# A change to a kernel

A Trainium2 kernel in Tile for eight cores. Each change is traced through the code before it is run; then its result is given, and at the end why.

## The inputs

From the reference program:

~~~python
kernel_name = 'mk_perceiver_d1_seqx_r2_d4f21a'
~~~

The reference program's inputs, by name, type and shape, before any split over the cores:

~~~text
x: bfloat16 [1, 512, 512]
ctx_768: bfloat16 [1, 8192, 384]
L0_xattn_Wq: bfloat16 [512, 512]
L0_xattn_bq: bfloat16 [512]
L0_xattn_Wk: bfloat16 [384, 512]
L0_xattn_bk: bfloat16 [512]
L0_xattn_Wv: bfloat16 [384, 512]
L0_xattn_bv: bfloat16 [512]
L0_xattn_Wo: bfloat16 [512, 512]
L0_xattn_bo: bfloat16 [512]
L0_attn_Wq: bfloat16 [512, 512]
L0_attn_Wk: bfloat16 [512, 512]
L0_attn_Wv: bfloat16 [512, 512]
L0_attn_Wo: bfloat16 [512, 512]
L0_ffn_gate_w: bfloat16 [512, 8]
L0_ffn_gate_b: bfloat16 [8]
L0_ffn_w1: bfloat16 [8, 512, 2048]
L0_ffn_b1: bfloat16 [8, 2048]
L0_ffn_w2: bfloat16 [8, 2048, 512]
L0_ffn_b2: bfloat16 [8, 512]
~~~

## The kernel

This version passes the check below. Parts that the changes do not touch are left out, as marked.

~~~python
import contextlib
import numpy as np
import ml_dtypes
import concourse.bass as bass
from concourse import mybir
F32 = mybir.dt.float32
BF = mybir.dt.bfloat16
U32 = mybir.dt.uint32
I32 = mybir.dt.int32
ACT = mybir.ActivationFunctionType
ALU = mybir.AluOpType
CORES = ("core_a", "core_b", "hbm")
RG = [list(range(8))]
EPS = 1e-5
# ... lines 15 to 25 stand in the diff
        "x": (None, CORES, None),
# ... lines 27 to 31 left out
def kernel(tc, ins, outs):
# ... lines 33 to 35 left out
    pid = nc.sync.partition_id()
# ... lines 37 to 49 left out
    percore_d = nc.inline_tensor(percore_np, name="percore_f32")
    ident32_d = nc.inline_tensor(np.eye(128, dtype=np.float32), name="ident_f32")
# ... lines 52 to 58 left out
    tab_d = nc.inline_tensor(tab_np.astype(ml_dtypes.bfloat16), name="tab_bf")
# ... lines 60 to 65 left out
    ):
        early = contextlib.ExitStack()
        ppool = early.enter_context(tc.sbuf_pool(name="pp", bufs=NPB))
        ep = early.enter_context(tc.sbuf_pool(name="early", bufs=1))
# ... lines 70 to 92 stand in the diff
        ident = identt[:]
# ... lines 94 to 105 left out
        V = ap.tile([128, 8, 16, 33], BF, name="V", tag="bigA")
        nc.gpsimd.memset(V[:, :, :, 32:33], 1.0)
        def rstd(out, var, P):
            tmp = ap.tile(list(out.shape), F32, name="ln" + out.tensor.name)
            nc.scalar.activation(out=tmp[:], in_=var, func=ACT.Ln, bias=epst[0:P, :])
# ... lines 111 to 117 stand in the diff
        WvT = wp.tile([128, 4, 64], BF, name="WvT")
# ... lines 119 to 129 left out
        units = []
# ... lines 131 to 133 left out
        NU = len(units)
        with tc.manual_schedule(engines={mybir.EngineType.PE, mybir.EngineType.SP}):
# ... lines 136 to 265 stand in the diff
                        dst, w = WqkT[:].rearrange("p a b -> p (a b)"), 512
                    elif kind == "v":
                        nc.tensor.transpose(sb[:, j * 64:(j + 1) * 64], Wv2[:, j * 128:(j + 1) * 128], ident[0:64, 0:64])
                        dst, w = WvT[:].rearrange("p a b -> p (a b)"), 256
# ... lines 270 to 278 stand in the diff
            q15 = ap.tile([64, 8, 64], BF, name="q15")
# ... lines 280 to 292 stand in the diff
                    nc.tensor.matmul(S[:, i * 512:(i + 1) * 512], lhsT=kk[r:r + 32, kt * 128:(kt + 1) * 128], rhs=qq.rearrange("p r (q t) -> p t (r q)", t=4), start=True, stop=True)
                P = ppool.tile([128, 1536], BF, tag="P", name="P")
                n = len(uu) * 512
                nc.scalar.activation(out=P[:, 0:n], in_=S[:, 0:n], func=ACT.Exp, scale=SCALE)
                Pb[u] = P
            def emit_PV(u):
                g, uu = units[u]
                h0, nh = groups[g]
                first = u == 0 or units[u - 1][0] != g
                if first:
                    Ob[g] = psO.tile([128, 512], F32, tag="O", name="O")
                Ov = Ob[g][:, 0:4 * nh * 33].rearrange("p (t h d) -> p t h d", t=4, h=nh)
                P = Pb.pop(u)
                for i, (kt, h) in enumerate(uu):
                    for t in range(4):
                        nc.tensor.matmul(Ov[:, t, h - h0, :], lhsT=P[:, i * 512 + t * 128:i * 512 + (t + 1) * 128], rhs=V[:, kt, h, :], start=(first and i == 0 and t == 0), stop=(kt == 7), skip_group_check=True)
                if u == NU - 1 or units[u + 1][0] != g:
                    send(g)
            recs = {}
            def send(g):
# ... lines 313 to 315 left out
                rec = ap.tile([128, 4 * nh * 33], BF, name=f"rec{g}")
                with tc.collective(replica_groups=RG, shared_outs=[rec[:]], sems=1) as cc:
                    (rsem,) = cc.sems
# ... lines 319 to 324 stand in the diff
                recv = recs[g][:].rearrange("p (t f) -> p t f", t=4)
                s = psp()
                for t in range(4):
                    nc.tensor.matmul(s[0:64, 0:nh * 33], lhsT=sel[:, t, :], rhs=recv[:, t, :], start=(t == 0), stop=(t == 3))
                sv = s[0:64, 0:nh * 33].rearrange("p (h d) -> p h d", h=nh)
                rl = rl_all[:, h0:h0 + nh, :]
                nc.vector.reciprocal(out=rl, in_=sv[:, :, 32:33])
                at = ap.tile([64, nh, 32], BF, name=f"at{g}")
                nc.vector.tensor_tensor(out=at[:], in0=sv[:, :, 0:32], in1=rl.broadcast_to([64, nh, 32]), op=ALU.mult)
                ats[g] = at
            def red2(g):
                h0, nh = groups[g]
                s2b = psp()[:].bitcast(BF)
                nc.tensor.transpose(s2b[0:nh * 32, 0:64], ats[g][:].rearrange("p h d -> p (h d)"), ident[0:64, 0:64])
                a = ap.tile([nh * 32, 64], BF, name=f"aT{g}")
                nc.vector.tensor_copy(out=a[:], in_=s2b[0:nh * 32, 0:64])
                aTs[g] = a
            def red3(g, a=None):
                a = a if a is not None else aTs[g][:]
                s = psp()
                for c in range(4):
                    nc.tensor.matmul(s[:, c * 64:(c + 1) * 64], lhsT=Wo[:, g, c * 128:(c + 1) * 128], rhs=a, start=(c == 0), stop=True, skip_group_check=True)
                nc.vector.tensor_tensor(out=xT[:], in0=xT[:], in1=s[:, 0:256].rearrange("p (c q) -> p c q", c=4), op=ALU.add)
            def xinit():
                sb = psp()[:].bitcast(BF)
# ... lines 350 to 380 stand in the diff
                return psT.tile([128, 512], F32, tag="T", name="T")
            blk = {0: (0, 0), 1: (1, 0), 3: (1, 384), 2: (2, 0)}
            SS = [[], []]
            def bias_mm(i, tab, first):
                for j in (0, 1, 3, 2):
                    n = 512 - 128 * j
                    b, c0 = blk[j]
# ... lines 388 to 397 stand in the diff
            def ln2_gather(x1T):
                sq1 = ap.tile([128, 4, 64], F32, name="sq1")
                nc.scalar.activation(out=sq1[:], in_=x1T[:], func=ACT.Square)
                mu = psO.tile([128, 512], F32, tag="O", name="O")
                for c in range(4):
                    nc.tensor.matmul(mu[:, 0:64], lhsT=onesm[:], rhs=x1T[:, c, :], start=(c == 0), stop=(c == 3))
                e2 = psp()
                for c in range(4):
                    nc.tensor.matmul(e2[:, 0:64], lhsT=onesm[:], rhs=sq1[:, c, :], start=(c == 0), stop=(c == 3))
                mu1 = ap.tile([128, 64], F32, name="mu1")
# ... lines 408 to 417 stand in the diff
                nc.vector.tensor_tensor(out=h2T[:], in0=xc[:], in1=rs2[:].unsqueeze(1).broadcast_to([128, 4, 64]), op=ALU.mult)
                H2 = ap.tile([128, 4, 8, 64], BF, name="H2")
                with tc.collective(replica_groups=RG, shared_outs=[H2[:]], sems=1) as cc:
                    (rsem,) = cc.sems
                    inc = cc.remote_dma_broadcast_einops(H2[:], h2T[:], remote_sem=rsem, repeat="R p c f -> S p c R f")
                    cc.wait_inc(rsem, inc, acquire=[H2[:]])
# ... lines 424 to 427 left out
                bank = [psO.tile([128, 512], F32, tag="O", name="O"), psp()]
# ... lines 429 to 439 left out
                s = psO.tile([128, 512], F32, tag="O", name="O")
# ... lines 441 to 444 left out
            def attn_out(a2, x1T):
                A2 = ap.tile([64, 8, 64], BF, name="A2")
                with tc.collective(replica_groups=RG, shared_outs=[A2[:]], sems=1) as cc:
                    (rsem,) = cc.sems
# ... lines 449 to 454 stand in the diff
                    nc.tensor.transpose(sb[:, c * 64:(c + 1) * 64], A2f[:, c * 128:(c + 1) * 128], ident[0:64, 0:64])
# ... lines 456 to 464 left out
            def gate(x2T, dispatch):
# ... lines 466 to 470 left out
                G = psO.tile([128, 512], F32, tag="O", name="O")
# ... lines 472 to 483 left out
                msq3 = ap.tile([64, 1], F32, name="msq3")
                nc.vector.tensor_tensor(out=msq3[:], in0=mu3, in1=mu3, op=ALU.mult)
# ... lines 486 to 492 stand in the diff
                nc.vector.scalar_tensor_tensor(lg[:], lg[:], rs3[:], gb[:], op0=ALU.mult, op1=ALU.add)
                m8 = ap.tile([64, 8], F32, name="m8")
                i8 = ap.tile([64, 8], U32, name="i8")
                nc.vector.max(m8[:], lg[:])
                nm = ap.tile([64, 1], F32, name="nm")
                nc.vector.tensor_scalar(nm[:], m8[:, 0:1], -1.0, None, op0=ALU.mult)
                nc.vector.max_index(i8[:], m8[:], lg[:])
                ex8 = ap.tile([64, 8], F32, name="ex8")
                sm = ap.tile([64, 1], F32, name="sm")
                nc.scalar.activation(out=ex8[:], in_=m8[:], func=ACT.Exp, bias=nm[:], accum_out=sm[:])
# ... lines 503 to 509 stand in the diff
                nc.vector.tensor_scalar(oneE[:], iota8, es[:], None, op0=ALU.is_equal)
# ... lines 511 to 536 left out
            def finish(x2p):
                FIN = [ap.tile([64, 8, 256], BF, name=f"FIN{n}") for n in range(2)]
# ... lines 539 to 541 left out
                with tc.collective(replica_groups=RG, shared_outs=[FIN[0][:], FIN[1][:]], sems=2) as cc:
                    inc = [cc.remote_dma_broadcast_einops(FIN[n][:], fin[n][:], remote_sem=cc.sems[n], repeat="R p f -> S p R f") for n in range(2)]
                    for n in range(2):
# ... lines 545 to 555 stand in the diff
                nc.tensor.matmul(s[0:32, 64:128], lhsT=recv[:, t, 32:33].broadcast_to([128, 32]), rhs=sel[:, t, :], start=(t == 0), stop=(t == 3), skip_group_check=True)
            for t in range(4):
                nc.tensor.matmul(s[0:32, 0:64], lhsT=recv[:, t, 0:32], rhs=sel[:, t, :], start=False, stop=(t == 3), skip_group_check=True)
            rl5 = ap.tile([32, 64], F32, name="rl5")
# ... lines 560 to 570 stand in the diff
                    b, c0 = blk[j]
# ... lines 572 to 574 left out
            for i in range(2):
                P = ppool.tile([128, 1536], BF, tag="P", name="P")
# ... lines 577 to 582 stand in the diff
                    nb = (t % 4) * 66
# ... lines 584 to 596 left out
            DB = [psO.tile([128, 512], F32, tag="O", name="O"), psp()]
# ... lines 598 to 603 left out
            with tc.collective(replica_groups=RG, shared_outs=[XS[:]], sems=1) as cc:
                inc0 = cc.remote_dma_broadcast_einops(XS[:].rearrange("p r c k -> p r (c k)"), xd[:].rearrange("p s c k -> p s (c k)"), remote_sem=cc.sems[0], rearrange="R p S f -> S p R f")
                cc.wait_inc(cc.sems[0], inc0, acquire=[XS[:]])
# ... lines 607 to 620 left out
            Dv = D[:].rearrange("q (j t p) -> q t j p", j=4, t=4)
# ... lines 622 to 633 stand in the diff
            nc.tensor.transpose(sb[0:8, 256:320], oneE[:], ident[0:64, 0:64])
            OH = ap.tile([128, 4, 64], BF, name="OH")
# ... lines 636 to 644 stand in the diff
# ... lines 645 to 663 left out
            ycc_cm = tc.collective(replica_groups=RG, shared_outs=[YRt[0][:], YRt[1][:]], sems=2)
            ycc = ycc_cm.__enter__()
            def ysend(k):
                inc = ycc.remote_dma_broadcast_einops(YRt[k][:], Yt[k][:], remote_sem=ycc.sems[k], rearrange="R (S p) f -> S (R p) f")
                ycc.wait_inc(ycc.sems[k], inc, acquire=[YRt[k][:]])
# ... lines 669 to 678 left out
            for n in range(2):
# ... lines 680 to 684 left out
                else:
# ... lines 686 to 701 stand in the diff
        with tc.If(v > 0):
            U = fbp.tile([64, 8, 16, 32], BF, name="U", tag="fbA")
            UR = fbp.tile([64, 8, 16, 32], BF, name="UR", tag="fbB")
# ... lines 705 to 727 left out
            for h in range(16):
                m, r0 = h // 4, 32 * (h % 4)
                for r in range(8):
                    Sc = fbp.tile([64, 1024], F32, name="Sc")
                    n2 = fbp.tile([64, 2], F32, name="n2")
# ... lines 733 to 739 stand in the diff
# ... lines 740 to 748 left out
            ns = fbp.tile([64, 1], F32, name="ns")
# ... lines 750 to 754 left out
            NS = fbp.tile([64, 8, 1], F32, name="NS")
            with tc.collective(replica_groups=RG, shared_outs=[NS[:]], sems=1) as cc:
                inc = cc.remote_dma_broadcast_einops(NS[:], nsb[:], remote_sem=cc.sems[0], repeat="R p f -> S p R f")
                cc.wait_inc(cc.sems[0], inc, acquire=[NS[:]])
# ... lines 759 to 770 left out
            with tc.collective(replica_groups=RG, shared_outs=[UR[:], mlr[:]], sems=2) as cc:
                inc1 = cc.remote_dma_broadcast_einops(mlr[:].rearrange("p r h d -> p r (h d)"), ml[:].rearrange("p r h d -> p r (h d)"), remote_sem=cc.sems[1], rearrange="R p S f -> S p R f")
                inc = cc.remote_dma_broadcast_einops(UR[:].rearrange("p r h d -> p r (h d)"), U[:].rearrange("p r h d -> p r (h d)"), remote_sem=cc.sems[0], rearrange="R p S f -> S p R f")
                cc.wait_inc(cc.sems[0], inc, acquire=[UR[:]])
                cc.wait_inc(cc.sems[1], inc1, acquire=[mlr[:]])
# ... lines 776 to 840 left out
            with tc.collective(replica_groups=RG, shared_outs=[XG[:], ES[:]], sems=2) as cc:
                inc0 = cc.remote_dma_broadcast_einops(XG[:], xsT[:], remote_sem=cc.sems[0], repeat="R p c f -> S p c R f")
# ... lines 843 to 871 left out
~~~

## The check

Each version is built for the chip and then run in the instruction-level simulator with its race detector on. The run must end, and the outputs must be finite and agree with the reference within bounds. A version can fail by a data race, a semaphore race, a deadlock, NaN or inf, wrong values, a read of memory that it has not written, or a refusal by the build. The simulator fills memory that was never written with NaN and refuses most reads of bytes that still belong to an earlier tile. Tile gives a tile its slot at its first write; tiles of one tag take their slots in the order in which the code first writes them, while other ready work may be reordered; a deadlock over slots is found when the kernel is built.

## Change 1, to the kernel above

~~~diff
--- before.py
+++ after.py
@@ -15,11 +15,14 @@
 SCALE = 32 ** -0.5
 CLAMP = 10000.0
 NEG = -1.0e30
-SELF_SHIFT = -36.0
+SELF_SHIFT = -44.0
 RL_LO, RL_HI = 1e-34, 1e30
 NPB = 5
-NDUM = 34
-ND1, ND2, ND3 = 4, 6, 4
+NDUM = 22
+ND3 = 4
+WARM0 = 12
+STEP = 1.3
+WE = (2, 0, 2, 2, 2, 6, 2, 6, 4, 7)
 KBIG, KSMALL = 48, 16
 def input_shard_spec():
     return {
@@ -70,23 +73,25 @@
         psS_cm = tc.psum_pool(name="psS", bufs=2)
         psS = psS_cm.__enter__()
         nc.scalar.preload_act_table_set("natural_log_exp_and_others")
+        brows = wp.tile([12, 128], BF, name="brows")
+        for k, n in enumerate(("L0_xattn_bq", "L0_xattn_bk", "L0_xattn_bo")):
+            nc.scalar.dma_start(out=brows[4 * k:4 * k + 4, :], in_=ins[n].rearrange("(m p) -> m p", p=128))
         def ps3():
             return psS.tile([128, 1536], F32, tag="S", name="S")
         def psp():
             return psP.tile([128, 512], F32, tag="P", name="Pb")
         xown = wp.tile([64, 512], BF, name="xown")
         nc.sync.dma_start(out=xown[:], in_=x_d[0])
-        brows = wp.tile([12, 128], BF, name="brows")
-        nc.scalar.dma_start(out=brows[0:4, :], in_=ins["L0_xattn_bq"].rearrange("(m p) -> m p", p=128))
-        nc.sync.dma_start(out=brows[4:8, :], in_=ins["L0_xattn_bk"].rearrange("(m p) -> m p", p=128))
-        nc.sync.dma_start(out=brows[8:12, :], in_=ins["L0_xattn_bo"].rearrange("(m p) -> m p", p=128))
-        Wq = ep.tile([128, 4, 512], BF, name="Wq")
-        nc.sync.dma_start(out=Wq[:], in_=ins["L0_xattn_Wq"].rearrange("(c p) n -> p c n", p=128))
         C = ep.tile([128, 8, 384], BF, name="C")
         cv = ins["ctx_768"][0].rearrange("(p t) d -> p t d", t=8)
         nc.sync.dma_start(out=C[:, 0:4, :], in_=cv[:, 0:4, :])
+        Wq = ep.tile([128, 4, 512], BF, name="Wq")
+        wqv = ins["L0_xattn_Wq"].rearrange("(c p) n -> p c n", p=128)
+        nc.sync.dma_start(out=Wq[:, :, 0:256], in_=wqv[:, :, 0:256])
         Wk = ep.tile([128, 3, 512], BF, name="Wk")
-        nc.sync.dma_start(out=Wk[:], in_=ins["L0_xattn_Wk"].rearrange("(c p) n -> p c n", p=128))
+        wkv = ins["L0_xattn_Wk"].rearrange("(c p) n -> p c n", p=128)
+        nc.sync.dma_start(out=Wk[:, :, 0:256], in_=wkv[:, :, 0:256])
+        nc.sync.dma_start(out=C[:, 4:8, :], in_=cv[:, 4:8, :])
         identt = wp.tile([128, 128], BF, name="identt")
         nc.gpsimd.memset(identt[:], 0.0)
         nc.gpsimd.affine_select(out=identt[:], in_=identt[:], pattern=[[1, 128]], compare_op=ALU.not_equal, fill=1.0, base=0, channel_multiplier=-1)
@@ -111,7 +116,10 @@
             nc.scalar.activation(out=out, in_=tmp[:], func=ACT.Exp, scale=-0.5)
         PEE = {mybir.EngineType.PE}
         bcol = wp.tile([128, 28], F32, name="bcol")
-        QT = ap.tile([128, 4, 8, 64], BF, name="QT")
+        QT0 = ap.tile([128, 8, 64], BF, name="QT0")
+        QTr = ap.tile([128, 3, 8, 64], BF, name="QTr")
+        def qt(m):
+            return QT0 if m == 0 else QTr[:, m - 1]
         ctxT = ep.tile([128, 3, 1024], BF, name="ctxT", tag="bigB")
         kT = [ap.tile([128, 1024], BF, name=f"kT{m}") for m in range(4)]
         WqkT = wp.tile([128, 4, 128], BF, name="WqkT")
@@ -136,130 +144,147 @@
             dm = ps3()
             for _ in range(NDUM):
                 nc.tensor.matmul(dm[:, 0:128], lhsT=ident, rhs=ident, start=True, stop=True)
-            pt = psO.tile([128, 512], F32, tag="O", name="O")
-            ptb = pt[:].bitcast(BF)
-            nc.tensor.transpose(ptb[:, 0:12], brows[:], ident[0:12, 0:12])
-            nc.vector.tensor_copy(out=bcol[:, 0:12], in_=ptb[:, 0:12])
-            s = psp()
+            ctx0 = [psp(), ps3(), ps3()]
+            def ctx_t0(c):
+                for k in range(4):
+                    nc.tensor.transpose(ctx0[c][:, 0:512].bitcast(BF)[:, k * 128:(k + 1) * 128], C[:, k, c * 128:(c + 1) * 128], ident)
+                (nc.scalar.copy if c == 1 else nc.vector.tensor_copy)(out=ctxT[:, c, 0:512], in_=ctx0[c][:, 0:512].bitcast(BF)[:, 0:512])
+            ctx_t0(0)
+            s = psO.tile([128, 512], F32, tag="O", name="O")
             sb = s[:].bitcast(BF)
             for c in range(4):
                 nc.tensor.transpose(sb[:, c * 64:(c + 1) * 64], xn[:, c * 128:(c + 1) * 128], ident[0:64, 0:64])
             xnT = ap.tile([128, 256], BF, name="xnT")
             nc.vector.tensor_copy(out=xnT[:], in_=sb[:, 0:256])
+            ctx_t0(1)
+            ctx_t0(2)
             s = psO.tile([128, 512], F32, tag="O", name="O")
-            for m in range(4):
-                for c in range(4):
-                    nc.tensor.matmul(s[:, m * 64:(m + 1) * 64], lhsT=Wq[:, c, m * 128:(m + 1) * 128], rhs=xnT[:, c * 64:(c + 1) * 64], start=(m == 0 and c == 0), stop=(c == 3), skip_group_check=True)
-            qown = ap.tile([128, 4, 64], BF, name="qown")
-            nc.vector.tensor_tensor(out=qown[:], in0=s[:, 0:256].rearrange("p (m f) -> p m f", m=4), in1=bcol[:, 0:4].unsqueeze(2).broadcast_to([128, 4, 64]), op=ALU.add)
-            with tc.collective(replica_groups=RG, shared_outs=[QT[:]], sems=1) as cc:
+            sb = s[:].bitcast(BF)
+            nc.tensor.transpose(sb[:, 0:12], brows[:], ident[0:12, 0:12])
+            nc.vector.tensor_copy(out=bcol[:, 0:12], in_=sb[:, 0:12])
+            def kproj(m, n, cuts=(0, 512)):
+                s = psp()
+                for c in range(3):
+                    nc.tensor.matmul(s[:], lhsT=Wk[:, c, m * 128:(m + 1) * 128], rhs=ctxT[:, c, n * 512:(n + 1) * 512], start=(c == 0), stop=(c == 2))
+                for a, b in zip(cuts, cuts[1:]):
+                    nc.vector.tensor_scalar(kT[m][:, n * 512 + a:n * 512 + b], s[:, a:b], bcol[:, 4 + m:5 + m], None, op0=ALU.add)
+            def qproj(s, ms):
+                for k, m in enumerate(ms):
+                    for c in range(4):
+                        nc.tensor.matmul(s[:, k * 64:(k + 1) * 64], lhsT=Wq[:, c, m * 128:(m + 1) * 128], rhs=xnT[:, c * 64:(c + 1) * 64], start=(k == 0 and c == 0), stop=(c == 3), skip_group_check=True)
+                q = ap.tile([128, len(ms), 64], BF, name=f"q{ms[0]}")
+                nc.vector.tensor_tensor(out=q[:], in0=s[:, 0:64 * len(ms)].rearrange("p (m f) -> p m f", f=64), in1=bcol[:, ms[0]:ms[-1] + 1].unsqueeze(2).broadcast_to([128, len(ms), 64]), op=ALU.add)
+                return q
+            q0 = qproj(psO.tile([128, 512], F32, tag="O", name="O"), [0])
+            with tc.collective(replica_groups=RG, shared_outs=[QT0[:]], sems=1) as cc:
                 (rsem,) = cc.sems
-                inc = cc.remote_dma_broadcast_einops(QT[:], qown[:], remote_sem=rsem, repeat="R p c f -> S p c R f")
-                cc.wait_inc(rsem, inc, acquire=[QT[:]])
-            nc.vector.tensor_copy(out=C[0:1, 4, 0:1], in_=qown[0:1, 0, 0:1])
-            nc.sync.dma_start(out=C[:, 4:8, :], in_=cv[:, 4:8, :])
+                inc = cc.remote_dma_broadcast_einops(QT0[:], q0[:, 0, :], remote_sem=rsem, repeat="R p f -> S p R f")
+                cc.wait_inc(rsem, inc, acquire=[QT0[:]])
+            kproj(0, 0, (0, 128, 512))
             Wv = ep.tile([128, 3, 512], BF, name="Wv")
+            nc.vector.tensor_copy(out=Wv[0:1, 0, 0:1], in_=q0[0:1, 0, 0:1])
             nc.sync.dma_start(out=Wv[:], in_=ins["L0_xattn_Wv"].rearrange("(c p) n -> p c n", p=128))
             bvb = ep.tile([128, 512], BF, name="bvb")
             nc.sync.dma_start(out=bvb[:], in_=ins["L0_xattn_bv"][:].unsqueeze(0).broadcast_to([128, 512]))
+            nc.sync.dma_start(out=Wq[:, :, 256:512], in_=wqv[:, :, 256:512])
+            nc.sync.dma_start(out=Wk[:, :, 256:512], in_=wkv[:, :, 256:512])
             selt = wp.tile([128, 256], BF, name="selt")
             nc.sync.dma_start(out=selt[:], in_=cst_d[:, :])
             sel = selt[:].rearrange("p (t j) -> p t j", t=4)
             percore = wp.tile([128, 4], F32, name="percore")
-            nc.sync.dma_start(out=percore[:], in_=percore_d[bass.ds(pid * 128, 128), :])
             Wo = wp.tile([96, 5, 512], BF, name="Wo")
-            nc.sync.dma_start(out=Wo[:], in_=ins["L0_xattn_Wo"][0:480, :].rearrange("(c p) n -> p c n", p=96))
             WoL = wp.tile([32, 512], BF, name="WoL")
-            nc.sync.dma_start(out=WoL[:], in_=ins["L0_xattn_Wo"][480:512, :])
             id32 = wp.tile([128, 128], F32, name="id32")
-            nc.sync.dma_start(out=id32[:], in_=ident32_d[:, :])
             Wqk2 = wp.tile([128, 512], BF, name="Wqk2")
-            nc.sync.dma_start(out=Wqk2[0:64, :], in_=ins["L0_attn_Wq"][:, :])
-            nc.sync.dma_start(out=Wqk2[64:128, :], in_=ins["L0_attn_Wk"][:, :])
             Wv2 = wp.tile([64, 512], BF, name="Wv2")
-            nc.sync.dma_start(out=Wv2[:], in_=ins["L0_attn_Wv"][:, :])
             Wo2 = wp.tile([128, 4, 512], BF, name="Wo2")
-            nc.sync.dma_start(out=Wo2[:], in_=ins["L0_attn_Wo"].rearrange("(c p) n -> p c n", p=128))
             gw = wp.tile([128, 4, 8], BF, name="gw")
-            nc.sync.dma_start(out=gw[:], in_=ins["L0_ffn_gate_w"].rearrange("(c p) n -> p c n", p=128))
             gb = wp.tile([64, 8], BF, name="gb")
-            nc.sync.dma_start(out=gb[:], in_=ins["L0_ffn_gate_b"][:].unsqueeze(0).broadcast_to([64, 8]))
             tab = wp.tile([64, 344], BF, name="tab")
-            nc.sync.dma_start(out=tab[:], in_=tab_d[:, :])
             ex = [7 - pid // 2, pid // 2]
             hoff = (pid % 2) * 1024
             b1rows = wp.tile([16, 128], BF, name="b1rows")
-            for i in range(2):
-                nc.sync.dma_start(out=b1rows[8 * i:8 * i + 8, :], in_=ins["L0_ffn_b1"][bass.ds(ex[i], 1), bass.ds(hoff, 1024)].rearrange("o (m p) -> (o m) p", p=128))
             b2 = wp.tile([8, 512], BF, name="b2")
-            nc.sync.dma_start(out=b2[:], in_=ins["L0_ffn_b2"][:, :])
             w1 = wp.tile([128, 2, 4, 1024], BF, name="w1")
             w2 = wp.tile([128, 2, 8, 512], BF, name="w2")
-            for i in range(2):
-                for c in range(2):
-                    nc.sync.dma_start(out=w1[:, i, 2 * c:2 * c + 2, :], in_=ins["L0_ffn_w1"][bass.ds(ex[i], 1), 256 * c:256 * c + 256, bass.ds(hoff, 1024)].rearrange("o (c p) n -> p (o c) n", p=128))
-            for i in range(2):
-                for m in range(2):
-                    nc.sync.dma_start(out=w2[:, i, 4 * m:4 * m + 4, :], in_=ins["L0_ffn_w2"][bass.ds(ex[i], 1), bass.ds(hoff + 512 * m, 512), :].rearrange("o (m p) n -> p (o m) n", p=128))
+            def late_loads():
+                nc.sync.dma_start(out=Wo[:], in_=ins["L0_xattn_Wo"][0:480, :].rearrange("(c p) n -> p c n", p=96))
+                nc.sync.dma_start(out=percore[:], in_=percore_d[bass.ds(pid * 128, 128), :])
+                nc.sync.dma_start(out=WoL[:], in_=ins["L0_xattn_Wo"][480:512, :])
+                nc.sync.dma_start(out=id32[:], in_=ident32_d[:, :])
+                nc.sync.dma_start(out=Wqk2[0:64, :], in_=ins["L0_attn_Wq"][:, :])
+                nc.sync.dma_start(out=Wqk2[64:128, :], in_=ins["L0_attn_Wk"][:, :])
+                nc.sync.dma_start(out=Wv2[:], in_=ins["L0_attn_Wv"][:, :])
+                nc.sync.dma_start(out=Wo2[:], in_=ins["L0_attn_Wo"].rearrange("(c p) n -> p c n", p=128))
+                nc.sync.dma_start(out=gw[:], in_=ins["L0_ffn_gate_w"].rearrange("(c p) n -> p c n", p=128))
+                nc.sync.dma_start(out=gb[:], in_=ins["L0_ffn_gate_b"][:].unsqueeze(0).broadcast_to([64, 8]))
+                nc.sync.dma_start(out=tab[:], in_=tab_d[:, :])
+                for i in range(2):
+                    nc.sync.dma_start(out=b1rows[8 * i:8 * i + 8, :], in_=ins["L0_ffn_b1"][bass.ds(ex[i], 1), bass.ds(hoff, 1024)].rearrange("o (m p) -> (o m) p", p=128))
+                nc.sync.dma_start(out=b2[:], in_=ins["L0_ffn_b2"][:, :])
+            def expert_loads():
+                for i in range(2):
+                    for c in range(2):
+                        nc.sync.dma_start(out=w1[:, i, 2 * c:2 * c + 2, :], in_=ins["L0_ffn_w1"][bass.ds(ex[i], 1), 256 * c:256 * c + 256, bass.ds(hoff, 1024)].rearrange("o (c p) n -> p (o c) n", p=128))
+                for i in range(2):
+                    for m in range(2):
+                        nc.sync.dma_start(out=w2[:, i, 4 * m:4 * m + 4, :], in_=ins["L0_ffn_w2"][bass.ds(ex[i], 1), bass.ds(hoff + 512 * m, 512), :].rearrange("o (m p) n -> p (o m) n", p=128))
             gwx = wp.tile([128, 4, 9], F32, name="gwx")
             nc.gpsimd.memset(gwx[:, :, 8:9], 1.0 / 512)
-            nc.gpsimd.tensor_copy(out=gwx[:, :, 0:8], in_=gw[:])
             onesm = wp.tile([128, 128], F32, name="onesm")
             nc.gpsimd.memset(onesm[:], 1.0 / 512)
-            dist = wp.tile([128, 512], F32, name="dist")
-            nc.gpsimd.iota(dist[:], pattern=[[1, 512]], base=0, channel_multiplier=-1, allow_small_or_imprecise_dtypes=True)
             bhi, blo = [], []
-            for i in range(2):
-                bf_ = wp.tile([128, 512], F32, name=f"bias{i}")
-                nc.gpsimd.tensor_scalar(bf_[:], dist[:], percore[:, 1 + i:2 + i], None, op0=ALU.mult)
-                nc.gpsimd.affine_select(out=bf_[:], in_=bf_[:], pattern=[[1, 512]], compare_op=ALU.is_ge, fill=NEG, base=0, channel_multiplier=-1)
-                hi = wp.tile([128, 512], BF, name=f"bhi{i}")
-                lo = wp.tile([128, 512], BF, name=f"blo{i}")
-                nc.gpsimd.tensor_copy(out=hi[:], in_=bf_[:])
-                nc.gpsimd.tensor_tensor(out=lo[:], in0=bf_[:], in1=hi[:], op=ALU.subtract)
-                bhi.append(hi)
-                blo.append(lo)
-            def ctx_t(half):
-                if half == 0:
-                    s = ps3()
-                    dst = [s[:, c * 512:(c + 1) * 512].bitcast(BF)[:, 0:512] for c in range(3)]
-                else:
-                    o, p = psO.tile([128, 512], F32, tag="O", name="O"), psp()
-                    dst = [o[:].bitcast(BF)[:, 0:512], o[:].bitcast(BF)[:, 512:1024], p[:].bitcast(BF)[:, 0:512]]
+            def bias_tables():
+                dist = wp.tile([128, 512], F32, name="dist")
+                nc.gpsimd.iota(dist[:], pattern=[[1, 512]], base=0, channel_multiplier=-1, allow_small_or_imprecise_dtypes=True)
+                for i in range(2):
+                    bf_ = wp.tile([128, 512], F32, name=f"bias{i}")
+                    nc.gpsimd.tensor_scalar(bf_[:], dist[:], percore[:, 1 + i:2 + i], None, op0=ALU.mult)
+                    nc.gpsimd.affine_select(out=bf_[:], in_=bf_[:], pattern=[[1, 512]], compare_op=ALU.is_ge, fill=NEG, base=0, channel_multiplier=-1)
+                    hi = wp.tile([128, 512], BF, name=f"bhi{i}")
+                    lo = wp.tile([128, 512], BF, name=f"blo{i}")
+                    nc.gpsimd.tensor_copy(out=hi[:], in_=bf_[:])
+                    nc.gpsimd.tensor_tensor(out=lo[:], in0=bf_[:], in1=hi[:], op=ALU.subtract)
+                    bhi.append(hi)
+                    blo.append(lo)
+            def ctx_t1():
+                o, p = psO.tile([128, 512], F32, tag="O", name="O"), psp()
+                dst = [o[:].bitcast(BF)[:, 0:512], o[:].bitcast(BF)[:, 512:1024], p[:].bitcast(BF)[:, 0:512]]
                 for c in (0, 1, 2):
                     for k in range(4):
-                        nc.tensor.transpose(dst[c][:, k * 128:(k + 1) * 128], C[:, half * 4 + k, c * 128:(c + 1) * 128], ident)
-                for c in (0, 1, 2):
-                    if half == 0 and c == 1:
-                        nc.scalar.copy(out=ctxT[:, c, 0:512], in_=dst[c])
-                    elif half == 0 or c == 2:
-                        nc.vector.tensor_copy(out=ctxT[:, c, half * 512:(half + 1) * 512], in_=dst[c])
-                    elif c == 1:
-                        nc.vector.tensor_copy(out=ctxT[:, 0:2, 512:1024], in_=o[:].bitcast(BF).rearrange("p (c n) -> p c n", c=2))
+                        nc.tensor.transpose(dst[c][:, k * 128:(k + 1) * 128], C[:, 4 + k, c * 128:(c + 1) * 128], ident)
+                nc.vector.tensor_copy(out=ctxT[:, 0:2, 512:1024], in_=o[:].bitcast(BF).rearrange("p (c n) -> p c n", c=2))
+                nc.vector.tensor_copy(out=ctxT[:, 2, 512:1024], in_=dst[2])
+            def qrest():
+                q = qproj(psp(), [1, 2, 3])
+                with tc.collective(replica_groups=RG, shared_outs=[QTr[:]], sems=1) as cc:
+                    (rsem,) = cc.sems
+                    inc = cc.remote_dma_broadcast_einops(QTr[:], q[:], remote_sem=rsem, repeat="R p c f -> S p c R f")
+                    cc.wait_inc(rsem, inc, acquire=[QTr[:]])
+                nc.vector.tensor_copy(out=Wo[0:1, 0, 0:1], in_=q[0:1, 0, 0:1])
+                late_loads()
+                bias_tables()
+                nc.gpsimd.tensor_copy(out=gwx[:, :, 0:8], in_=gw[:])
             def b1col():
-                ptb = psp()[:].bitcast(BF)
+                ptb = pst()[:].bitcast(BF)
                 nc.tensor.transpose(ptb[:, 0:16], b1rows[:], ident[0:16, 0:16])
-                nc.vector.tensor_copy(out=bcol[:, 12:28], in_=ptb[:, 0:16])
-            def kproj(m, n):
+                nc.scalar.copy(out=bcol[:, 12:28], in_=ptb[:, 0:16])
+            def vproj(k2, n, nq):
                 s = psp()
-                for c in range(3):
-                    nc.tensor.matmul(s[:], lhsT=Wk[:, c, m * 128:(m + 1) * 128], rhs=ctxT[:, c, n * 512:(n + 1) * 512], start=(c == 0), stop=(c == 2))
-                nc.vector.tensor_scalar(kT[m][:, n * 512:(n + 1) * 512], s[:], bcol[:, 4 + m:5 + m], None, op0=ALU.add)
-            def vproj(k2, n):
-                s = psp()
+                w = 128 * nq
                 for k in range(2):
                     kt = 2 * k2 + k
                     for c in range(3):
-                        nc.tensor.matmul(s[:, k * 256:(k + 1) * 256], lhsT=ctxT[:, c, kt * 128:(kt + 1) * 128], rhs=Wv[:, c, n * 256:(n + 1) * 256], start=(c == 0 and k == 0), stop=(c == 2), skip_group_check=True)
-                nc.vector.tensor_tensor(out=V[:, 2 * k2:2 * k2 + 2, 8 * n:8 * n + 8, 0:32], in0=s[:].rearrange("p (k h d) -> p k h d", k=2, d=32), in1=bvb[:, n * 256:(n + 1) * 256].rearrange("p (h d) -> p h d", d=32).unsqueeze(1).broadcast_to([128, 2, 8, 32]), op=ALU.add)
+                        nc.tensor.matmul(s[:, k * w:(k + 1) * w], lhsT=ctxT[:, c, kt * 128:(kt + 1) * 128], rhs=Wv[:, c, n * 128:n * 128 + w], start=(c == 0 and k == 0), stop=(c == 2), skip_group_check=True)
+                nc.vector.tensor_tensor(out=V[:, 2 * k2:2 * k2 + 2, 4 * n:4 * n + 4 * nq, 0:32], in0=s[:, 0:2 * w].rearrange("p (k h d) -> p k h d", k=2, d=32), in1=bvb[:, n * 128:n * 128 + w].rearrange("p (h d) -> p h d", d=32).unsqueeze(1).broadcast_to([128, 2, 4 * nq, 32]), op=ALU.add)
             gsum = wp.tile([64, 8], F32, name="gsum")
             def gatesum():
-                s = psp()
+                s = pst()
                 for c in range(4):
                     nc.tensor.matmul(s[0:64, 0:8], lhsT=onesm[:, 0:64], rhs=gwx[:, c, 0:8], start=(c == 0), stop=(c == 3))
-                nc.vector.tensor_scalar(gsum[:], s[0:64, 0:8], 512.0, None, op0=ALU.mult)
+                nc.scalar.mul(gsum[:], s[0:64, 0:8], 512.0)
             def wtrans(kind, e=0):
-                sb = psp()[:].bitcast(BF)
+                sb = (pst() if kind == "o" else psp())[:].bitcast(BF)
                 for j in range(4):
                     if kind == "qk":
                         nc.tensor.transpose(sb[:, j * 128:(j + 1) * 128], Wqk2[:, j * 128:(j + 1) * 128], ident)
@@ -270,9 +295,7 @@
                     else:
                         nc.tensor.transpose(sb[:, j * 128:(j + 1) * 128], Wo2[:, j, e * 128:(e + 1) * 128], ident)
                         dst, w = WoT[:, e, :], 512
-                nc.vector.tensor_copy(out=dst, in_=sb[:, 0:w])
-            ctx_t(0)
-            kproj(0, 0)
+                (nc.scalar.copy if kind == "o" else nc.vector.tensor_copy)(out=dst, in_=sb[:, 0:w])
             rl_all = ap.tile([64, 15, 1], F32, name="rl_all")
             Pb, Ob = {}, {}
             k15 = ap.tile([64, 1024], BF, name="k15")
@@ -280,13 +303,13 @@
             def dup15():
                 for i in range(2):
                     nc.sync.dma_start(out=k15[32 * i:32 * i + 32, :], in_=kT[3][96:128, :])
-                    nc.sync.dma_start(out=q15[32 * i:32 * i + 32, :, :], in_=QT[96:128, 3, :, :])
+                    nc.sync.dma_start(out=q15[32 * i:32 * i + 32, :, :], in_=QTr[96:128, 2, :, :])
             def emit_S(u):
                 g, uu = units[u]
                 S = ps3()
                 for i, (kt, h) in enumerate(uu):
                     m, r = h // 4, 32 * (h % 4)
-                    kk, qq = kT[m], QT[r:r + 32, m, :, :]
+                    kk, qq = kT[m], qt(m)[r:r + 32, :, :]
                     if h == 15 and i < 2:
                         r = 32 * i
                         kk, qq = k15, q15[r:r + 32, :, :]
@@ -319,6 +342,9 @@
                     inc = cc.remote_dma_broadcast_einops(rec[:], Osb[:], remote_sem=rsem, rearrange="R (S p) f -> S (R p) f")
                     cc.wait_inc(rsem, inc, acquire=[rec[:]])
                 recs[g] = rec
+                if g == 0:
+                    nc.gpsimd.tensor_copy(out=w1[0:1, 0, 0, 0:1], in_=rec[0:1, 0:1])
+                    expert_loads()
             ats, aTs = {}, {}
             def red1(g):
                 h0, nh = groups[g]
@@ -350,31 +376,118 @@
                 for c in range(4):
                     nc.tensor.transpose(sb[:, c * 64:(c + 1) * 64], xown[:, c * 128:(c + 1) * 128], ident[0:64, 0:64])
                 nc.vector.tensor_tensor(out=xT[:], in0=sb[:, 0:256].rearrange("p (c q) -> p c q", c=4), in1=bcol[:, 8:12].unsqueeze(2).broadcast_to([128, 4, 64]), op=ALU.add)
-            fill = {0: [lambda: kproj(0, 1)], 1: [lambda: vproj(0, 0)], 2: [lambda: emit_PV(0), lambda: vproj(1, 0)],
-                    3: [lambda: emit_PV(1), lambda: emit_PV(2)], 4: [lambda: vproj(2, 0), lambda: emit_PV(3)], 5: [lambda: emit_PV(4), lambda: kproj(1, 0)],
-                    6: [lambda: vproj(3, 0), lambda: emit_PV(5)], 7: [lambda: emit_PV(6), lambda: emit_PV(7)],
-                    8: [lambda: kproj(1, 1)], 9: [xinit], 10: [lambda: kproj(2, 0)], 14: [lambda: vproj(0, 1)], 15: [lambda: vproj(1, 1)], 16: [lambda: kproj(2, 1)],
-                    17: [lambda: vproj(2, 1)], 18: [lambda: vproj(3, 1)], 22: [lambda: kproj(3, 0)], 24: [lambda: kproj(3, 1), dup15], 25: [b1col], 38: [gatesum],
-                    26: [lambda: wtrans("qk")], 30: [lambda: wtrans("v")], 31: [lambda: wtrans("o", 0)], 32: [lambda: wtrans("o", 1)], 33: [lambda: wtrans("o", 2)], 34: [lambda: wtrans("o", 3)]}
+            guarded = []
+            def warm(d, n):
+                for _ in range(n if not guarded else 0):
+                    nc.tensor.matmul(d[:], lhsT=ident, rhs=ctxT[:, 0, 0:512], start=True, stop=True, skip_group_check=True)
             last = {g: max(u for u in range(NU) if units[u][0] == g) for g in range(6)}
-            for g in range(4):
-                for k, f in enumerate((red1, red2, red3)):
-                    assert last[g] + 4 + k not in fill
-                    fill[last[g] + 4 + k] = [lambda f=f, g=g: f(g)]
+            INF = 1e9
+            work = [[6, 2.5, 0.5, 0.4, "", qrest], [16, 10, 0.2, 0.35, "", xinit]]
+            first_k = {1: (8, 12), 2: (16, 20), 3: (32, 36)}
+            for m in (1, 2, 3):
+                for n in range(2):
+                    work.append([first_k[m][n] - 1, 0 if m == 1 else 6, 0.85, 0.66, ("k", m, n), lambda m=m, n=n: kproj(m, n)])
+            for n, u0, nq in ((0, 0, 1), (1, 8, 1), (2, 16, 2)):
+                for k2 in range(4):
+                    work.append([u0 + 2 * k2 + 2, 0.6, 0.42 * nq, 0.33 * nq, ("v", k2, n), lambda k2=k2, n=n, nq=nq: vproj(k2, n, nq)])
+            for a in [("qk",), ("v",)]:
+                work.append([37, 24, 0.35, 0.35, "", lambda a=a: wtrans(*a)])
+            reds = []
+            for g in range(5):
+                prev = None
+                for k, (f, e) in enumerate(((red1, 0.45), (red2, 0.2), (red3, 0.4))):
+                    if g < 4 or k == 0:
+                        w = [min(last[g] + 16, 37) + k, INF, 0.2, e, ("r", g, k), lambda f=f, g=g: f(g)]
+                        reds.append(w)
+                        work.append(w)
+            T, ps_free, dve_free, po_free = 0.0, 0.0, 0.0, 0.0
+            done = {("k", 0, 0): 0.0}
+            ex_end, pv_end = {-2: 0.0, -1: 0.0}, {}
+            ns, npv = 0, 0
+            loads_end = 0.0
+            def k_needs(k):
+                return [("k", h // 4, kt // 4) for kt, h in units[k][1]]
+            def v_needs(k):
+                return [("v", kt // 2, min(h // 4, 2)) for kt, h in units[k][1]]
+            ctx_t1()
             emit_S(0)
             emit_S(1)
-            ctx_t(1)
-            for u in range(NU):
-                if u + 2 < NU:
-                    emit_S(u + 2)
-                for f in fill.get(u, []):
-                    f()
-                if u > 7:
-                    emit_PV(u)
+            for k in range(2):
+                T += 0.37
+                ex_end[k] = max(ex_end[k - 1], T + 0.2) + 1.34
+                ns += 1
+            work.append([4, 0, 0.85, 0.66, ("k", 0, 1), lambda: kproj(0, 1)])
+            while ns < NU or npv < NU or work:
+                cand = []
+                if ns < NU:
+                    assert True
+                    if all(n in done for n in k_needs(ns)):
+                        s_at = max([ex_end[ns - 2] + 0.1] + [done[n] for n in k_needs(ns)])
+                        cand.append((s_at, 0, "S", None))
+                    else:
+                        s_at = INF
+                if ns >= NU:
+                    s_at = INF
+                if npv < ns and all(n in done for n in v_needs(npv)):
+                    at = max([ex_end[npv] + 0.15] + [done[n] for n in v_needs(npv)])
+                    g = units[npv][0]
+                    if npv == 0 or units[npv - 1][0] != g:
+                        at = max(at, po_free)
+                    cand.append((at, 1 if ns - npv >= 5 else 3, "PV", None))
+                if work:
+                    w = min(work, key=lambda w: (max(w[1] - max(T, ps_free), 0), w[0]))
+                    if w[1] < INF:
+                        cand.append((max(w[1], ps_free), 2, "W", w))
+                def fits(c):
+                    if c[2] == "S" or s_at == INF:
+                        return True
+                    return max(T, c[0]) + (c[3][2] if c[2] == "W" else 0.4) <= s_at + 0.75
+                ok = [c for c in cand if fits(c)] or cand
+                now = [c for c in ok if c[0] <= T]
+                if now:
+                    c = min(now, key=lambda c: c[1])
+                else:
+                    c = min(ok, key=lambda c: c[0])
+                    if c[0] - T > 0.3 and ps_free <= T and T > 8:
+                        warm(psp(), 1)
+                        T += 0.25
+                        continue
+                T = max(T, c[0])
+                if c[2] == "S":
+                    emit_S(ns)
+                    T += 0.37
+                    ex_end[ns] = max(ex_end[ns - 1], T + 0.2, pv_end.get(ns - NPB, INF if ns >= NPB else 0.0)) + 1.34
+                    ns += 1
+                elif c[2] == "PV":
+                    emit_PV(npv)
+                    T += 0.41
+                    pv_end[npv] = T
+                    g = units[npv][0]
+                    if npv == last[g]:
+                        dve_free = max(dve_free, T + 0.2) + 0.48
+                        po_free = dve_free + 0.1
+                        x = po_free + 1.6
+                        if g == 0:
+                            loads_end = x + 13.0
+                        if g == 1:
+                            x = max(x, loads_end)
+                        for w in reds:
+                            if w[4][1] == g:
+                                w[1] = x
+                    npv += 1
+                else:
+                    w = c[3]
+                    work.remove(w)
+                    w[5]()
+                    T += w[2]
+                    dve_free = max(dve_free, T + 0.2) + w[3]
+                    ps_free = dve_free + 0.1
+                    done[w[4]] = ps_free
+                    if w[4] == ("k", 3, 1):
+                        dup15()
+            red2(4)
             def dummies(n):
-                d = psp()
-                for _ in range(n):
-                    nc.tensor.matmul(d[:], lhsT=ident, rhs=bhi[0][:], start=True, stop=True)
+                warm(psp(), n)
             psS_cm.__exit__(None, None, None)
             psT = es_.enter_context(tc.psum_pool(name="psT", bufs=6, reuse_waits="tile"))
             def pst():
@@ -388,10 +501,13 @@
                     if first and c0 == 0:
                         SS[i].append(pst())
                     nc.tensor.matmul(SS[i][b][:, c0:c0 + n], lhsT=ident, rhs=tab[:, 0:n], start=(first and c0 == 0), stop=False, skip_group_check=True)
-            def add_last(a5):
-                s = psp()
-                for c in range(4):
-                    nc.tensor.matmul(s[:, c * 64:(c + 1) * 64], lhsT=WoL[:, c * 128:(c + 1) * 128], rhs=a5, start=(c == 0), stop=True, skip_group_check=True)
+            def wo_mm(s, w, a, first):
+                for c in range(4):
+                    nc.tensor.matmul(s[:, c * 64:(c + 1) * 64], lhsT=w[:, c * 128:(c + 1) * 128], rhs=a, start=(first and c == 0), stop=True, skip_group_check=True)
+            def add_last(a5, s=None):
+                first = s is None
+                s = s if s is not None else psp()
+                wo_mm(s, WoL, a5, first)
                 x1T = ap.tile([128, 4, 64], F32, name="x1T")
                 nc.vector.tensor_tensor(out=x1T[:], in0=xT[:], in1=s[:, 0:256].rearrange("p (c q) -> p c q", c=4), op=ALU.add)
                 return x1T
@@ -408,10 +524,11 @@
                 nc.vector.tensor_copy(out=mu1[:], in_=mu[:, 0:64])
                 musq = ap.tile([128, 64], F32, name="musq")
                 nc.vector.tensor_tensor(out=musq[:], in0=mu1[:], in1=mu1[:], op=ALU.mult)
+                var = ap.tile([128, 64], F32, name="var")
+                nc.vector.tensor_tensor(out=var[:], in0=e2[:, 0:64], in1=musq[:], op=ALU.subtract)
+                nc.vector.tensor_scalar(var[:], var[:], 0.0, None, op0=ALU.max)
                 xc = ap.tile([128, 4, 64], F32, name="xc")
                 nc.vector.tensor_tensor(out=xc[:], in0=x1T[:], in1=mu1[:].unsqueeze(1).broadcast_to([128, 4, 64]), op=ALU.subtract)
-                var = ap.tile([128, 64], F32, name="var")
-                nc.vector.scalar_tensor_tensor(var[:], e2[:, 0:64], 1.000001, musq[:], op0=ALU.mult, op1=ALU.subtract)
                 rs2 = ap.tile([128, 64], F32, name="rs2")
                 rstd(rs2[:], var[:], 128)
                 h2T = ap.tile([128, 4, 64], BF, name="h2T")
@@ -449,6 +566,7 @@
                     inc = cc.remote_dma_broadcast_einops(A2[:], a2[:], remote_sem=rsem, rearrange="R p S f -> S p R f")
                     cc.wait_inc(rsem, inc, acquire=[A2[:]])
                 A2f = A2[:].rearrange("p r f -> p (r f)")
+                warm(pst(), WE[8])
                 s = psO.tile([128, 512], F32, tag="O", name="O")
                 sb = s[:].bitcast(BF)
                 for c in range(4):
@@ -486,7 +604,7 @@
                 nmu = ap.tile([64, 1], F32, name="nmu")
                 nc.vector.tensor_scalar(nmu[:], mu3, -1.0, None, op0=ALU.mult)
                 var3 = ap.tile([64, 1], F32, name="var3")
-                nc.vector.scalar_tensor_tensor(var3[:], e2[0:64, 0:1], 1.000001, msq3[:], op0=ALU.mult, op1=ALU.subtract)
+                nc.vector.tensor_scalar(var3[:], e2[0:64, 0:1], msq3[:], 0.0, op0=ALU.subtract, op1=ALU.max)
                 rs3 = ap.tile([64, 1], F32, name="rs3")
                 rstd(rs3[:], var3[:], 64)
                 nc.vector.scalar_tensor_tensor(lg[:], gsum[:], nmu[:], Gs[:, 0:8], op0=ALU.mult, op1=ALU.add)
@@ -503,7 +621,7 @@
                 i8f = ap.tile([64, 2], F32, name="i8f")
                 nc.vector.tensor_copy(out=i8f[:], in_=i8[:, 0:2])
                 g1 = ap.tile([64, 1], F32, name="g1")
-                nc.vector.tensor_scalar(g1[:], ex8[:, 1:2], 0.0, None, op0=ALU.is_gt)
+                nc.vector.tensor_scalar(g1[:], m8[:, 1:2], nm[:], -87.33, op0=ALU.add, op1=ALU.is_gt)
                 es = ap.tile([64, 1], F32, name="es")
                 nc.vector.scalar_tensor_tensor(es[:], i8f[:, 1:2], g1[:], i8f[:, 0:1], op0=ALU.mult, op1=ALU.max)
                 oneE = ap.tile([64, 8], BF, name="oneE")
@@ -545,11 +663,9 @@
                         cc.wait_inc(cc.sems[n], inc[n], acquire=[FIN[n][:]])
                 for n in range(2):
                     nc.sync.dma_start(out=out_d[0].rearrange("(r p) f -> p r f", p=64)[:, :, n * 256:(n + 1) * 256], in_=FIN[n][:])
-            red1(4)
-            bias_mm(0, bhi[0], True)
-            red2(4)
-            bias_mm(0, blo[0], False)
-            red3(4)
+            wtrans("o", 0)
+            wtrans("o", 1)
+            warm(pst(), WE[0])
             recv = recs[5][:].rearrange("p (t f) -> p t f", t=4)
             s = psO.tile([128, 512], F32, tag="O", name="O")
             for t in range(4):
@@ -560,11 +676,22 @@
             nc.vector.reciprocal(out=rl5[:], in_=s[0:32, 64:128])
             aT5 = ap.tile([32, 64], BF, name="aT5")
             nc.vector.tensor_tensor(out=aT5[:], in0=s[0:32, 0:64], in1=rl5[:], op=ALU.mult)
-            x1T = add_last(aT5[:])
+            s = psp()
+            wo_mm(s, Wo[:, 4, :], aTs[4][:], True)
+            wtrans("o", 2)
+            wtrans("o", 3)
+            b1col()
+            warm(pst(), WE[2])
+            x1T = add_last(aT5[:], s)
+            gatesum()
+            warm(pst(), WE[3])
             H2 = ln2_gather(x1T)
-            bias_mm(1, bhi[1], True)
-            bias_mm(1, blo[1], False)
+            for i in range(2):
+                bias_mm(i, bhi[i], True)
+                bias_mm(i, blo[i], False)
+            warm(psp(), WE[5])
             qs, ks, Vs = qk_proj(H2)
+            warm(psO.tile([128, 512], F32, tag="O", name="O"), WE[6])
             for j in (0, 1, 3, 2):
                 n = 512 - 128 * j
                 for i in range(2):
@@ -577,6 +704,7 @@
                 for b, n in ((0, 512), (1, 512), (2, 256)):
                     nc.scalar.activation(out=P[:, b * 512:b * 512 + n], in_=SS[i][b][:, 0:n], func=ACT.Exp, scale=SCALE, bias=shift[:])
                 Ps.append(P)
+            warm(pst(), WE[7])
             OB = [psO.tile([128, 512], F32, tag="O", name="O"), psp()]
             for i in range(2):
                 for t in range(8):
@@ -622,12 +750,11 @@
             for u in range(2):
                 nc.gpsimd.tensor_copy(out=Dd[:, :, :, u, :], in_=Dv)
             Ddf = Dd[:].rearrange("q t j u p -> q t (j u p)")
-            dummies(ND1)
-            s = psp()
+            s = pst()
             nc.tensor.matmul(s[:, 0:4], lhsT=ones64[:], rhs=cnt[:], start=True, stop=True)
             tot = ap.tile([128, 1], F32, name="tot")
             nc.vector.tensor_reduce(out=tot[:], in_=s[:, 0:4], axis=mybir.AxisListType.X, op=ALU.add)
-            s = psO.tile([128, 512], F32, tag="O", name="O")
+            s = pst()
             sb = s[:].bitcast(BF)
             for t in range(4):
                 nc.tensor.transpose(sb[:, t * 64:(t + 1) * 64], Ddf[:, t, :], ident[0:64, 0:64])
@@ -636,9 +763,9 @@
             nc.vector.tensor_copy(out=OH[:].rearrange("p t q -> p (t q)"), in_=sb[:, 0:256])
             oneET = ap.tile([8, 64], BF, name="oneET")
             nc.vector.tensor_copy(out=oneET[:], in_=sb[0:8, 256:320])
-            dummies(ND2)
             for n in range(2):
                 nc.tensor.matmul(x2p[n][0:64, 0:256], lhsT=oneET[:], rhs=b2[:, n * 256:(n + 1) * 256], start=False, stop=False, skip_group_check=True)
+            warm(pst(), WE[9])
             hT = ap.tile([128, 8, 512], BF, name="hT")
             NB = KBIG * 8
             XSt = XS[:].rearrange("p r c (t q) -> p c t r q", q=16)
@@ -686,16 +813,17 @@
                     nc.scalar.copy(out=Y[1][:, 1, 0:256], in_=s[:, 0:256])
             ysend(1)
             ycc_cm.__exit__(None, None, None)
-            for t in range(4):
-                if t == 2:
+            for t, n in ((0, 0), (0, 1), (1, 0), (1, 1), (2, 0), (3, 0), (2, 1), (3, 1)):
+                if (t, n) == (2, 0):
                     f = psO.tile([128, 512], F32, tag="O", name="O")
                     nc.tensor.matmul(f[0:1, 0:1], lhsT=YRt[0][:, 1024:1025], rhs=onesb[:], start=True, stop=True)
                     flag = ap.tile([1, 1], I32, name="flag")
                     nc.vector.tensor_scalar(flag[:], f[0:1, 0:1], 1.0, None, op0=ALU.min)
                     dummies(ND3)
-                for n in range(2):
+                if True:
                     nc.tensor.matmul(x2p[n][0:64, 0:256], lhsT=OH[:, t, :], rhs=YR[t // 2][:, t % 2, n * 256:(n + 1) * 256], start=False, stop=(t == 3), skip_group_check=True)
             finish(x2p)
+        guarded.append(True)
         early.close()
         fbp = es_.enter_context(tc.sbuf_pool(name="fb", bufs=1))
         v = nc.values_load(flag[:], min_val=0, max_val=1)
@@ -733,7 +861,7 @@
                     for b in range(2):
                         s = pst()
                         sl = Sc[:, b * 512:(b + 1) * 512]
-                        nc.tensor.matmul(s[0:64, :], lhsT=QT[r0:r0 + 32, m, r, :], rhs=kT[m][r0:r0 + 32, b * 512:(b + 1) * 512], start=True, stop=True)
+                        nc.tensor.matmul(s[0:64, :], lhsT=qt(m)[r0:r0 + 32, r, :], rhs=kT[m][r0:r0 + 32, b * 512:(b + 1) * 512], start=True, stop=True)
                         nc.vector.tensor_copy(out=sl, in_=s[0:64, :])
                         jk = fbp.tile([64, 512], BF, name="jk")
                         nc.vector.scalar_tensor_tensor(jk[:], sl, 1.0, sl, op0=ALU.mult, op1=ALU.not_equal, accum_out=n2[:, b:b + 1])
~~~

### Trace

1. Hunks in order.
 - Constants: `SELF_SHIFT` -44, `NDUM` 22, `WE` of ten entries.
 - Loads: `brows` moves to three scalar DMAs; `C`, `Wq`, `Wk` load in parts.
 - `QT` splits into `QT0` and `QTr`, with `qt(m)`.
 - Start: `ctx0` banks, `kproj` with cuts, `qproj`, `qrest`, `late_loads`, `expert_loads`, `bias_tables`, `ctx_t1`, `vproj` with `nq`. `b1col`, `gatesum` and `wtrans("o")` move to `pst()` and ScalarE.
 - `send` adds a copy into `w1` and `expert_loads()`.
 - The fixed `fill` table becomes a build-time list scheduler; `warm` reads `ctxT`.
 - Tail: `wo_mm`, `add_last(a5, s)`, clamped variances, a new `g1`, warm matmuls, `pst()` for `tot` and `OH`, reordered final accumulation, and `guarded`.

2. Biases. The loop writes `brows` rows 0:4, 4:8, 8:12 from bq, bk, bo. The transpose fills `bcol[:, 0:12]`. `qproj` reads 0:4, `kproj` reads `4 + m`, `xinit` reads 8:12. The order agrees and every column is written before use.

3. Startup PSUM. `ps3()` is three banks with two slots, so six banks. Tag "S" is first written as `dm`, `ctx0[1]`, `ctx0[2]`, then S(0). `ctx0[2]` takes `dm`'s slot after the dummy matmuls, and `dm` has no reader. Tag "P": `ctx0[0]`, `kproj(0,0)`, `p` in `ctx_t1`, each drained by VectorE before its successor. Tag "O": `xnT`, `bcol`, `q0`, `o`, then `Ob[0]`. Each evacuation needs only earlier work.

4. Split loads. `q0` uses `Wq` columns 0:128, inside the first 256. `kproj(0,...)` and `kproj(1,...)` use `Wk` columns below 256. `qrest` (m = 1..3) reads up to 512, written by the later `Wq[:, :, 256:512]` DMA, emitted before the scheduler. `C[:, 4:8]` is loaded before `ctx_t1`. All bytes have writers.

5. Does any S read `QTr` before `qrest`? `k_needs` checks only the k tiles. In `work`, `qrest` has deadline 6 and release 2.5; `k(1,0)` has deadline 7. Reductions use groups of at most three heads (`Wo` is [96,5,512]), and `first_k` places k(1,0) at unit 8. By hand:
 - S0 ends at T=0.37 with `ex_end` 1.91; S1 at 0.74 with 3.25.
 - `v(0,0)` ends at 1.16, `v(1,0)` at 2.21, S2 at 2.58, PV0 at 2.99, `k(0,1)` at 3.84, S3 at 4.21, PV1 at 4.62, PV2 at 5.15, S4 at 5.52.
 - `qrest` has zero wait and deadline 6 from then on, and heads its tie with `v(2,0)`. It is emitted long before unit 8.
 
 `dup15` follows `k(3,1)`, which unit 36 needs, so `k15` and `q15` precede the head-15 units at the end.

6. Can the scheduler wedge? An S emitted with five units outstanding makes `ex_end` equal to `INF`, which propagates. The hand run shows a lead of about two: S is spaced by the 1.34 of each exp, while S plus PV costs 0.78. All k and v work totals about 13 over roughly 57, and PV is eligible as soon as V is done. A group border delays PV by about 0.8. Nothing traced brings the lead near six. `P` has `NPB` = 5 slots, so no exp waits on a PV queued behind a blocked S.

7. Order of reductions. A red gets a finite release only after `emit_PV(last[g])`, which calls `send`, so `recs[g]` exists. Deadlines rise by k within a group, so red1, red2, red3 keep order. `xinit` (release 10, deadline 16) beats red3(0) (deadline 25). `Wo` loads were emitted in `qrest`. red2(4) follows the loop, after red1(4) leaves `work`.

8. `vproj`: n=0,1 give w=128 and heads 4n..4n+4; n=2 gives w=256 and heads 8..16. `v_needs` uses `min(h // 4, 2)`. The output `s[:, 0:2 * w]` fits one bank. Only the first matmul starts; the second k region finds cleared bits and overwrites, which the Trainium skill's PSUM page states for disjoint columns under one `first_mm`.

9. SP order. `Wo` DMAs wait on a VectorE copy of `q`; `expert_loads` waits on the GpSimd copy from `rec` of group 0, whose send needs no SP load queued later. `dup15` comes after both and needs nothing queued behind it. Pool's bias work waits for `percore`, on SP in `late_loads`. No cycle appears.

10. Tail banks. `wo_mm(s, Wo[:, 4, :], ..., True)` holds one P bank; `wtrans`, `b1col` and `warm` in between take `pst()`. `add_last` accumulates WoL with `start=False` onto the same columns, a proper sum. `ln2_gather` takes P only afterwards. `bias_mm` holds six "T" slots until the exps; warms between use `psp()` and `psO`, and `warm(pst(), WE[7])` comes after the exps. No wait on a live slot from its own queue.

11. `warm` reads `ctxT`, of `ep` with tag "bigB". Would another tile take that slot first? No printed line writes one; the left-out lines are not guessed at. `early.close()` follows `guarded.append(True)`, so fallback warms run zero matmuls. Their unused `pst()` has no write and so takes no slot.

12. Operands. `tensor_scalar` with `msq3[:]` or `nm[:]` uses a [64,1] fp32 pointer and an immediate. `e2` is the sole PSUM tensor input. ScalarE copies and `mul` read PSUM into SBUF. All are legal for their engines.

13. Values. exp(-44) is near 8e-20, and bf16 keeps fp32's exponent range. Variances are clamped at 0 before Ln with `epst`. The final order visits each (t, n) once, with t=3 last per n. The `flag` read at (2, 0) uses `YRt[0]`, already received.

14. Forecast. The riskiest new access is the late `warm` read of `ctxT`, bounded by `guarded` before `early.close()`; next is the scheduler's lead, held by exp spacing. No printed line fails, so the version is expected to pass, with residual doubt over left-out tags.

Verdict before the run: it passes the check (chance of passing: 73 in 100).

### Result

The version passed the check.

## Why change 1 passed

A near version deadlocked:

~~~text
concourse.bass_interp.DeadlockException: Deadlock detected!
Core 0, ins I-2010, BassTilePoolBoundary (release boundary of pool early) from kernel.py::825 deadlocked waiting for instruction I-8526, InstMatmult from kernel.py::381 to complete in instruction I-2010
Core 0, ins I-2010, BassTilePoolBoundary (release boundary of pool early) from kernel.py::825 deadlocked waiting for instruction I-8527, InstMatmult from kernel.py::381 to complete in instruction I-2010
Core 0, ins I-2010, BassTilePoolBoundary (release boundary of pool early) from kernel.py::825 deadlocked waiting for instruction I-8957, BassTileRelease from test.py::544 to start in instruction I-2010
[cut]
~~~

From that version to this one:

~~~diff
--- before.py
+++ after.py
@@ -377,6 +377,7 @@
                     nc.tensor.transpose(sb[:, c * 64:(c + 1) * 64], xown[:, c * 128:(c + 1) * 128], ident[0:64, 0:64])
                 nc.vector.tensor_tensor(out=xT[:], in0=sb[:, 0:256].rearrange("p (c q) -> p c q", c=4), in1=bcol[:, 8:12].unsqueeze(2).broadcast_to([128, 4, 64]), op=ALU.add)
+            guarded = []
             def warm(d, n):
-                for _ in range(n):
+                for _ in range(n if not guarded else 0):
                     nc.tensor.matmul(d[:], lhsT=ident, rhs=ctxT[:, 0, 0:512], start=True, stop=True, skip_group_check=True)
             last = {g: max(u for u in range(NU) if units[u][0] == g) for g in range(6)}
@@ -823,4 +824,5 @@
                     nc.tensor.matmul(x2p[n][0:64, 0:256], lhsT=OH[:, t, :], rhs=YR[t // 2][:, t % 2, n * 256:(n + 1) * 256], start=False, stop=(t == 3), skip_group_check=True)
             finish(x2p)
+        guarded.append(True)
         early.close()
         fbp = es_.enter_context(tc.sbuf_pool(name="fb", bufs=1))
~~~

The weak place is `warm`, which reads `ctxT[:, 0, 0:512]`. `ctxT` comes from `ep`, a pool of the `early` stack, and `early.close()` releases that pool before the block under `tc.If(v > 0)`. The deciding rule comes from the message and the code: the release boundary of pool `early` waits for the recorded readers of its tiles, so no such reader may be issued in the block under `tc.If(v > 0)`, which uses tiles of pool `fb`, opened after `early.close()` on the same bytes, and so itself waits for the boundary.

In the near version `warm` had no guard. Any call of `warm` after `early.close()` would add matmuls that read `ctxT` later in the program than the boundary, while the boundary waits for those matmuls. The message shows this shape: I-2010, `BassTilePoolBoundary (release boundary of pool early)`, waits for `InstMatmult` I-8526 and I-8527, whose ids are far later than its own. By the hunk headers of the diff, line 381 of the near version is the matmul in `warm` and line 825 is `early.close()`, so those matmuls are the ones in `warm`; the message names no tile. The message is cut, so the two matmuls it shows do not tell how many there are.

In this version `guarded.append(True)` runs just before `early.close()`, and `range(n if not guarded else 0)` then emits nothing. Helpers that contain a warm call, such as `attn_out` with `warm(pst(), WE[8])`, can be called again later without touching `ctxT`. The later calls themselves stand in lines left out.

On a chip. No chip run of this version is shown, and a pass in the simulator leaves that open.

The trace in hindsight. The forecast was right. Step 11 decided it: it named the `warm` read of `ctxT` and closed it with `guarded.append(True)` before `early.close()`. It did not name the harm prevented, a wait of the pool boundary on later matmuls. That fallback code calls `warm` rests on left-out lines.

Step 5 holds: `qrest` has deadline 6 and `v(2,0)` has `u0 + 2 * k2 + 2` = 6, release 0.6, so it is a tie, which list order gives to `qrest`. The result settles the question of step 6 about a wedge and bears out the values of step 13, in the simulator only.

To carry over. When a helper that is also called from a block after a pool's release is given a read of a tile from that pool, and the block uses a later pool on the same bytes, check that no call in the block issues such a read, because the block waits for the release boundary and the boundary waits for all readers of the pool's tiles.
